# A change to a kernel

A Trainium2 kernel in raw Bass for eight cores. Each change is traced through the code before it is run; then its result is given, and at the end why.

## The inputs

From the reference program:

~~~python
kernel_name = 'mk_recurrent_d1_jaxref_1024_9d6f33'
def setup_inputs(seed: int = 0):
    np.random.seed(seed)
    _w = jnp.asarray
    def _L0_attn_setup():
        import jax, jax.numpy as jnp
        import numpy as np
        D_MODEL = 1024
        N_HEADS = 16
        D_K = D_MODEL // N_HEADS
        THETA = 10000.0
        EPS = 1e-08
        def _apply_rope(t):
            s = t.shape[-2]
            pos = jnp.arange(s, dtype=jnp.float32)
            kidx = jnp.arange(D_K // 2, dtype=jnp.float32)
            ang = pos[:, None] / THETA ** (2.0 * kidx / D_K)
            cos, sin = (jnp.cos(ang), jnp.sin(ang))
            x1 = t[..., 0::2]
            x2 = t[..., 1::2]
            r1 = cos * x1 - sin * x2
            r2 = sin * x1 + cos * x2
            return jnp.stack([r1, r2], axis=-1).reshape(t.shape)
        def _my_softmax(x, axis):
            m = jnp.max(x, axis=axis, keepdims=True)
            e = jnp.exp(x - m)
            return e / (jnp.sum(e, axis=axis, keepdims=True) + EPS)
        key = jax.random.key(seed)
        ks = jax.random.split(key, 9)
        B, S = (4, 2048)
        x = jax.random.normal(ks[0], (B, S, D_MODEL), dtype=jnp.float32)
        scale = 0.02
        Wq = jax.random.normal(ks[1], (D_MODEL, D_MODEL), dtype=jnp.float32) * scale
        Wk = jax.random.normal(ks[2], (D_MODEL, D_MODEL), dtype=jnp.float32) * scale
        Wv = jax.random.normal(ks[3], (D_MODEL, D_MODEL), dtype=jnp.float32) * scale
        Wo = jax.random.normal(ks[4], (D_MODEL, D_MODEL), dtype=jnp.float32) * scale
        bq = jax.random.normal(ks[5], (D_MODEL,), dtype=jnp.float32) * scale
        bk = jax.random.normal(ks[6], (D_MODEL,), dtype=jnp.float32) * scale
        bv = jax.random.normal(ks[7], (D_MODEL,), dtype=jnp.float32) * scale
        bo = jax.random.normal(ks[8], (D_MODEL,), dtype=jnp.float32) * scale
        return {'x': x, 'Wq': Wq, 'bq': bq, 'Wk': Wk, 'bk': bk, 'Wv': Wv, 'bv': bv, 'Wo': Wo, 'bo': bo}
    _L0_attn_in = _L0_attn_setup()
    def _L0_ffn_setup():
        import jax, jax.numpy as jnp
        import numpy as np
        DIM = 1024
        HIDDEN = 3072
        SCALE = 1.0 / 127.0
        def _dequant(w_int, dtype):
            return w_int.astype(dtype) * jnp.asarray(SCALE, dtype)
        key = jax.random.key(seed)
        k_x, k_g, k_u, k_d = jax.random.split(key, 4)
        x = jax.random.normal(k_x, (4, 2048, DIM), dtype=jnp.float32)
        w_gate = jax.random.randint(k_g, (HIDDEN, DIM), -127, 128, dtype=jnp.int32)
        w_up = jax.random.randint(k_u, (HIDDEN, DIM), -127, 128, dtype=jnp.int32)
        w_down = jax.random.randint(k_d, (DIM, HIDDEN), -127, 128, dtype=jnp.int32)
        return {'x': x, 'w_gate': w_gate, 'w_up': w_up, 'w_down': w_down}
    _L0_ffn_in = _L0_ffn_setup()
    _d = {
        "L0_attn_x": _L0_attn_in["x"],
        "L0_attn_Wq": _L0_attn_in["Wq"],
        "L0_attn_bq": _L0_attn_in["bq"],
        "L0_attn_Wk": _L0_attn_in["Wk"],
        "L0_attn_bk": _L0_attn_in["bk"],
        "L0_attn_Wv": _L0_attn_in["Wv"],
        "L0_attn_bv": _L0_attn_in["bv"],
        "L0_attn_Wo": _L0_attn_in["Wo"],
        "L0_attn_bo": _L0_attn_in["bo"],
        "L0_ffn_w_gate": _L0_ffn_in["w_gate"],
        "L0_ffn_w_up": _L0_ffn_in["w_up"],
        "L0_ffn_w_down": _L0_ffn_in["w_down"],
    }
    _x0 = _d["L0_attn_x"]
    _d["L0_attn_x"] = jax.random.normal(jax.random.fold_in(jax.random.key(seed), 1), (8, 4096, 1024), dtype=_x0.dtype)
    del _x0
    return _d
~~~

## The kernel

This version passes the check below. Parts that the changes do not touch are left out, as marked.

~~~python
import contextlib
import numpy as np
import ml_dtypes
import concourse.bass as bass
import concourse.mybir as mybir
from concourse.bass_utils import run_bass_kernel_spmd
F32 = mybir.dt.float32
BF16 = mybir.dt.bfloat16
I32 = mybir.dt.int32
AF = mybir.ActivationFunctionType
ALU = mybir.AluOpType
D = 1024
NH = 16
DK = 64
NG = 8
HID = 3072
NHC = HID // 128
NDC = D // 128
NWT = 2 * NHC + 3 * NDC
SWAP = [(i + 16) % 32 for i in range(32)]
def key_tiles(it, i):
    if i < 4 * it:
        return [(i, 512, 0, 0)]
    return {0: [(4 * it, 512, 0, 0)],
            1: [(4 * it + 1, 384, 128, 0), (4 * it + 3, 128, 384, 384)],
            2: [(4 * it + 2, 256, 256, 0)]}[i - 4 * it]
def context_blocks(it):
    if it == 0:
        return [(5, [0, 1, 2])]
    return ([(5, [0, 1, 2, 3])] + [(i + 3, [i, i + 1]) for i in range(4, 4 * it, 2)]
            + [(4 * it + 4, [4 * it, 4 * it + 1, 4 * it + 2])])
class Plan:
    def __init__(self, nIT):
        self.nIT = nIT
        self.steps = [(g, it, i) for g in range(NG) for it in range(nIT) for i in range(4 * it + 3)]
        self.n = len(self.steps)
        self.first = {}
        for s, (g, it, i) in enumerate(self.steps):
            if i == 0:
                self.first[g, it] = s
        self.halves, self.half_at, self.freed, self.group_end, self.end_slot = [], {}, {}, {}, {}
        for g in range(NG):
            for it in range(nIT):
                blocks = context_blocks(it)
                b = self.first[g, it]
                for n, (slot, steps) in enumerate(blocks):
                    for second in range(2):
                        self.half_at.setdefault(b + slot + second, []).append(len(self.halves))
                        self.halves.append(([b + i for i in steps], second, n == 0, n == len(blocks) - 1))
                    for i in steps:
                        self.freed[b + i] = len(self.halves)
                self.group_end[self.group_index(g, it)] = len(self.halves)
                self.end_slot.setdefault(b + slot + 1, []).append(self.group_index(g, it))
        self.last_slot = max(self.half_at)
        self.first_slot = -16
        self._order(nIT)
        self._place(nIT)
    def group_index(self, g, it):
        return g * self.nIT + it
    def _order(self, nIT):
        f = [("T", 0, 0, 0), ("T", 0, 0, 1),
             ("P", 0, 0, 0), ("T", 0, 1, 0), ("V", 0, 0, 0), ("T", 0, 1, 1), ("V", 0, 0, 1),
             ("P", 0, 1, 0), ("V", 0, 1, 0), ("V", 0, 1, 1)]
        for tt in range(2, nIT):
            f += [("T", 0, tt, 0), ("T", 0, tt, 1),
                  ("P", 0, tt, 0), ("V", 0, tt, 0), ("V", 0, tt, 1)]
        for g in range(1, NG):
            for tt in range(nIT):
                f += [("P", g, tt, 0)]
                if g % 2 == 0:
                    f += [("V", g // 2, tt, 0), ("V", g // 2, tt, 1)]
        self.fill = f
        self.at = {k: n for n, k in enumerate(f)}
        self.rope_at = {}
        for n, (kind, g, tt, _) in enumerate(f):
            if kind == "P":
                self.rope_at["Q", g, tt] = len(self.rope_at)
                self.rope_at["K", g, tt] = len(self.rope_at)
    def _place(self, nIT):
        cost = {"T": 16 * 64, "P": 16 * 216, "V": 16 * 108}
        due, early = [], []
        for kind, g, tt, part in self.fill:
            if kind == "V":
                due.append(self.first[2 * g, tt] - 5)
                early.append(self.first[2 * g - 1, 0] + 6 if g > 0 else -99)
            elif kind == "T":
                due.append(self.first[0, tt] - 12)
                early.append(-99)
            else:
                due.append(self.first[g, tt] - 9)
                early.append(self.first[g - 1, 0] if g > 0 else -99)
        run = 1 << 30
        for k in reversed(range(len(due))):
            run = min(run, due[k])
            due[k] = run
        self.fill_units, self.fill_done, self.t_slot = {}, {}, {}
        n = 0
        for s in (-10, -9, -8, -7, -6, -5, -4, -3):
            self._put(n, s)
            n += 1
        pe = {}
        for s, (g, it, i) in enumerate(self.steps):
            ns = sum(w for _, w, _, _ in key_tiles(it, i)) * 216 // 512
            pe[s - 1] = pe.get(s - 1, 0) + ns
        for slot, ks in self.half_at.items():
            for k in ks:
                for p in self.halves[k][0]:
                    _, it, i = self.steps[p]
                    pe[slot] = pe.get(slot, 0) + sum(w for _, w, _, _ in key_tiles(it, i)) * 216 // 512
        done_units = 0
        acc = 0.0
        ended = -9
        for s in range(0, self.n):
            level, need, base, t = 0.0, 0.0, 0.0, s
            for k in range(n, len(self.fill)):
                need += cost[self.fill[k][0]] * ((16 - done_units) / 16 if k == n else 1.0)
                while t <= max(due[k], s):
                    base += pe.get(t, 0)
                    t += 1
                level = max(level, (need + base) / (t - s))
            acc += level - pe.get(s, 0)
            while n < len(self.fill) and acc > 0 and early[n] <= s and (ended < s - 1 or s < due[n] + 2 < 45 and self.fill[n][0] != "T"):
                acc -= cost[self.fill[n][0]] / 16
                done_units += 1
                self.fill_units[s] = self.fill_units.get(s, 0) + 1
                if done_units == 8 and s > 40:
                    break
                if done_units == 16:
                    self.fill_done.setdefault(s, []).append(n)
                    ended = s
                    if self.fill[n][0] == "T":
                        self._tokens(n, s)
                    n, done_units = n + 1, 0
            if n == len(self.fill) or early[n] > s:
                acc = 0.0
            acc = min(max(acc, -800.0), 2400.0)
        assert n == len(self.fill), (n, len(self.fill))
    def _put(self, n, s):
        self.fill_units[s] = 16
        self.fill_done[s] = [n]
        if self.fill[n][0] == "T":
            self._tokens(n, s)
    def _tokens(self, n, s):
        for k in range(2):
            self.t_slot[4 * self.fill[n][2] + 2 * self.fill[n][3] + k] = s
def build_program(S):
    nIT = S // 512
    nRT = S // 128
    nJT = S // 128
    plan = Plan(nIT)
    NSTEP = plan.n
    NGRP = NG * nIT
    NFILL = len(plan.fill)
    NROPE = len(plan.rope_at)
    SLOTS = range(plan.first_slot, plan.last_slot + 4)
    nc = bass.Bass("TRN2", target_bir_lowering=False)
    xin = nc.dram_tensor("x", [S, D], F32, kind="ExternalInput").ap()
    wq_l = nc.dram_tensor("wq_l", [NG, 128, D], F32, kind="ExternalInput").ap()
    wk_l = nc.dram_tensor("wk_l", [NG, 128, D], F32, kind="ExternalInput").ap()
    wv_l = nc.dram_tensor("wv_l", [NG // 2, 128, 2 * D], F32, kind="ExternalInput").ap()
    wo_l = nc.dram_tensor("wo_l", [128, NDC * D], F32, kind="ExternalInput").ap()
    bq_l = nc.dram_tensor("bq_l", [128, NG], F32, kind="ExternalInput").ap()
    bk_l = nc.dram_tensor("bk_l", [128, NG], F32, kind="ExternalInput").ap()
    bo_l = nc.dram_tensor("bo_l", [128, NDC], F32, kind="ExternalInput").ap()
    bv_l = nc.dram_tensor("bv_l", [1, D], F32, kind="ExternalInput").ap()
    ctab_d = nc.dram_tensor("ctab", [128, S], BF16, kind="ExternalInput").ap()
    stab_d = nc.dram_tensor("stab", [128, S], BF16, kind="ExternalInput").ap()
    tri_d = nc.dram_tensor("tri", [128, 256], BF16, kind="ExternalInput").ap()
    id_d = nc.dram_tensor("ident", [128, 128], BF16, kind="ExternalInput").ap()
    wf_l = nc.dram_tensor("wf_l", [NWT, 128, D], I32, kind="ExternalInput").ap()
    wsc = nc.dram_tensor("wsc", [NWT, 128, D], BF16, kind="Internal").ap()
    ctx_d = nc.dram_tensor("ctx_d", [nIT, 128, NG, 512], BF16, kind="Internal").ap()
    out_d = nc.dram_tensor("out", [S, D], F32, kind="ExternalOutput").ap()
    stack = contextlib.ExitStack()
    with stack:
        sb = lambda name, shape, dt: stack.enter_context(nc.sbuf_tensor(name, shape, dt)).ap()
        sem = lambda name: stack.enter_context(nc.semaphore(name))
        xnT = sb("xnT", [128, NDC * S], BF16)
        tabs = sb("tabs", [128, 2 * S], BF16)
        QK = sb("QK", [128, 10 * 512 + 2 * S], BF16)
        VT = sb("VT", [128, 3 * nJT * 192], BF16)
        PR = sb("PR", [128, 8 * 1024], BF16)
# ... lines 183 to 188 left out
        tri = sb("tri_s", [128, 256], BF16)
        idn = sb("id_s", [128, 128], BF16)
        bqs = sb("bqs", [128, NG], F32)
        bks = sb("bks", [128, NG], F32)
        bos = sb("bos", [128, NDC], F32)
        lnst = sb("lnst", [128, 24], F32)
        lnag = sb("lnag", [128, 4 * 2], F32)
        lnlg = sb("lnlg", [128, 4], F32)
        lnsc = sb("lnsc", [128, 4], F32)
        lnbi = sb("lnbi", [128, 4], F32)
        rden = sb("rden", [128, 16], F32)
        epsv = sb("epsv", [128, 1], F32)
        ctab, stab = tabs[:, 0:S], tabs[:, S:2 * S]
        Qs = [QK[:, i * 512:(i + 1) * 512] for i in range(10)]
        Ks = [QK[:, 5120 + i * S:5120 + (i + 1) * S] for i in range(2)]
        Vs = [VT[:, i * nJT * 192:(i + 1) * nJT * 192] for i in range(3)]
        P = [PR[:, i * 1024:(i + 1) * 1024] for i in range(8)]
# ... lines 206 to 210 left out
        xl = ([lnx[:, i * 2048:(i + 1) * 2048].bitcast(F32) for i in range(3)]
              + [Vs[2][:, i * 2048:(i + 1) * 2048].bitcast(F32) for i in range(3)])
        xnb = [lnx[:, 6144 + i * 1024:6144 + (i + 1) * 1024] for i in range(3)]
        UA, UB, TD, RB = [nrm[:, i * 1024:(i + 1) * 1024].bitcast(F32) for i in range(4)]
        cb = [cbs[:, i * 512:(i + 1) * 512] for i in range(2)]
        NW = 9
        W = [lnx[:, i * 1024:(i + 1) * 1024] for i in range(NW)]
# ... lines 218 to 224 left out
        SS = stack.enter_context(nc.psum_tensor("SS", [128, 2048], F32)).ap()
        CC = stack.enter_context(nc.psum_tensor("CC", [128, 1024], F32)).ap()
        FF = stack.enter_context(nc.psum_tensor("FF", [128, 1024], F32)).ap()
        Sl = [SS[:, i * 1024:(i + 1) * 1024] for i in range(2)]
        C = [CC[:, i * 512:(i + 1) * 512] for i in range(2)]
        F = [FF[:, i * 512:(i + 1) * 512] for i in range(2)]
        F_bf = [f.bitcast(BF16) for f in F]
        bank = F + [SS[:, i * 512:(i + 1) * 512] for i in range(4)]
        tpb = [c.bitcast(BF16) for c in C]
        s_id, s_tab, s_small, s_one = sem("s_id"), sem("s_tab"), sem("s_small"), sem("s_one")
        s_wq, s_wk = [sem("s_wq0"), sem("s_wq1")], [sem("s_wk0"), sem("s_wk1")]
        s_wv = sem("s_wv")
        s_x = [sem(f"s_x{i}") for i in range(6)]
        s_bn, s_aggr, s_lnl, s_rstd = sem("s_bn"), sem("s_aggr"), sem("s_lnl"), sem("s_rstd")
        s_nmr, s_xnb = sem("s_nmr"), sem("s_xnb")
        s_fhalf, s_fill, s_fev = sem("s_fhalf"), sem("s_fill"), sem("s_fev")
        s_rsh, s_rcos, s_rsin, s_rope = sem("s_rsh"), sem("s_rcos"), sem("s_rsin"), sem("s_rope")
        s_qk, s_exp, s_mask = sem("s_qk"), sem("s_exp"), sem("s_mask")
# ... lines 243 to 262 left out
        def masks_before(g, it):
            return plan.group_index(g, it) * 3
        with nc.Block() as block:
            @block.gpsimd
            def _(pool):
                pool.dma_start(out=wq_s[0], in_=wq_l[0]).then_inc(s_wq[0], 16)
                pool.dma_start(out=wk_s[0], in_=wk_l[0]).then_inc(s_wk[0], 16)
                pool.memset(epsv, 1e-5).then_inc(s_one, 1)
                pool.dma_start(out=wv_s, in_=wv_l[0]).then_inc(s_wv, 16)
                pool.memset(V4[0][:, :, 1, :], 1.0).then_inc(s_one, 1)
                pool.memset(V4[1][:, :, 1, :], 1.0).then_inc(s_one, 1)
                pool.dma_start(out=wq_s[1], in_=wq_l[1]).then_inc(s_wq[1], 16)
                pool.dma_start(out=wk_s[1], in_=wk_l[1]).then_inc(s_wk[1], 16)
                pool.wait_ge(s_xnb, nRT)
                pool.memset(V4[2][:, :, 1, :], 1.0).then_inc(s_one, 1)
                conv = list(range(NWT))
                for g in range(NG):
# ... lines 280 to 283 left out
                    if g % 2 == 0 and g + 2 < NG:
                        pool.wait_ge(s_fill, 2 * plan.at["V", g // 2, nIT - 1, 1] + 2)
                        pool.dma_start(out=wv_s, in_=wv_l[g // 2 + 1]).then_inc(s_wv, 16)
                    if g + 2 < NG:
                        pool.wait_ge(s_fill, 2 * plan.at["P", g, nIT - 1, 0] + 2)
                        pool.dma_start(out=wq_s[g % 2], in_=wq_l[g + 2]).then_inc(s_wq[g % 2], 16)
                        pool.dma_start(out=wk_s[g % 2], in_=wk_l[g + 2]).then_inc(s_wk[g % 2], 16)
                pool.wait_ge(s_rope, NROPE)
                pool.dma_start(out=wo_s, in_=wo_l).then_inc(s_wo, 16)
                def load_context(t):
                    G = (NG - 1) * nIT + t
                    pool.wait_ge(s_cst[t % 2], 16 * (G // 2 + 1))
                    if t == 0:
                        pool.wait_ge(s_fill, 2 * NFILL)
                    elif t == 1:
                        pool.wait_ge(s_ctx, 2 * plan.group_end[NGRP - 1])
                    else:
                        pool.wait_ge(s_o, NDC * (t - 1))
                    pool.dma_start(out=ctile[t % 2], in_=ctx_d[t].rearrange("p g c -> p (g c)")).then_inc(s_ct[t % 2], 16)
                def load_x(rt):
                    if rt >= 6:
                        pool.wait_ge(s_st[rt % 6], 16 * (rt // 6))
                    pool.dma_start(out=xr[rt % 6], in_=xin[rt * 128:(rt + 1) * 128, :]).then_inc(s_xr[rt % 6], 16)
# ... lines 307 to 321 left out
                for i in range(6):
                    pool.wait_ge(s_st[i], 16 * len(range(i, nRT, 6)))
            @block.sync
            def _(sp):
                def load_x(rt):
                    if rt >= 6:
                        sp.wait_ge(s_xnb, rt - 5)
                    sp.dma_start(out=xl[rt % 6], in_=xin[rt * 128:(rt + 1) * 128, :]).then_inc(s_x[rt % 6], 16)
                def load_weight(n):
                    if n >= NW:
                        sp.wait_ge(s_wdone, n - NW + 1)
                    sp.dma_start(out=W[n % NW], in_=wsc[n % NWT]).then_inc(s_w[n % NW], 16)
                sp.dma_start(out=idn, in_=id_d).then_inc(s_id, 16)
                for rt in range(4):
                    load_x(rt)
                for dst, src in ((tri, tri_d), (bqs, bq_l), (bks, bk_l), (bos, bo_l),
                                 (bvb, bv_l.broadcast_to([128, D]))):
                    sp.dma_start(out=dst, in_=src).then_inc(s_small, 16)
                sp.dma_start(out=ctab, in_=ctab_d).then_inc(s_tab, 16)
                sp.dma_start(out=stab, in_=stab_d).then_inc(s_tab, 16)
                load_x(4)
                load_x(5)
                for s in SLOTS:
                    for n in plan.fill_done.get(s, []):
                        kind, g, tt, half = plan.fill[n]
                        for rt in range(4 * tt + 2 * half + 6, 4 * tt + 2 * half + 8):
                            if kind == "T" and rt < nRT:
                                load_x(rt)
                    for G in plan.end_slot.get(s - 2, []):
                        g, it = divmod(G, nIT)
                        sp.wait_ge(s_cn, 2 * G + 2)
                        sp.dma_start(out=ctx_d[it][:, g, :], in_=cb[G % 2]).then_inc(s_cst[G % 2], 16)
                    if s == NSTEP - 30:
                        sp.wait_ge(s_conv, 16 * NWT)
                        sp.wait_ge(s_fill, 2 * plan.at["T", 0, nIT - 1, 1] + 2)
                        for n in range(NW):
                            load_weight(n)
# ... lines 359 to 361 left out
            def _(pe):
                def half_rows(h, out, w, x, start, stop):
                    r = slice(64 * h, 64 * h + 64)
                    return pe.matmul(out, w[r], x[r], start=start, stop=stop, skip_group_check=True,
                                     tile_position=(64 * h, 0))
                def fill():
                    halves_done = 0
                    for n, (kind, g, tt, half) in enumerate(plan.fill):
                        if n >= 1:
                            pe.wait_ge(s_fev, 2 * n)
                        rt = 4 * tt + 2 * half
                        if kind == "T":
                            for k in range(2):
                                pe.wait_ge(s_xnb, rt + k + 1)
                                for d in range(NDC):
                                    mm = pe.transpose(F_bf[k][:, d * 128:(d + 1) * 128],
                                                      xnb[(rt + k) % 3][:, d * 128:(d + 1) * 128], idn)
                                    if d == NDC - 1:
                                        mm.then_inc(s_fill, 1)
                                    yield
                            continue
                        if g == 0:
                            pe.wait_ge(s_fev, 2 * plan.at["T", 0, tt, 1] + 2)
                        if kind == "V":
                            pe.wait_ge(s_wv, 16 * (g + 1))
                        else:
                            pe.wait_ge(s_wq[g % 2], 16 * (g // 2 + 1))
                            pe.wait_ge(s_wk[g % 2], 16 * (g // 2 + 1))
                        for second in range(2):
                            if second:
                                halves_done += 2
                                pe.wait_ge(s_fhalf, halves_done)
                            for d in range(NDC):
# ... lines 395 to 405 left out
                                if d == NDC - 1:
                                    m0.then_inc(s_fill if second else s_fhalf, 1)
                                    m1.then_inc(s_fill if second else s_fhalf, 1)
                                yield
                pe.wait_ge(s_id, 16)
                filler = fill()
                for s in SLOTS:
                    if 0 <= s + 1 < NSTEP:
                        g, it, i = plan.steps[s + 1]
                        if s + 1 >= 2:
                            pe.wait_ge(s_exp, s)
                        if i == 0:
                            pe.wait_ge(s_rope, plan.rope_at["Q", g, it] + 1)
# ... lines 419 to 433 left out
                    for k in plan.half_at.get(s, []):
                        ps, second, first, last = plan.halves[k]
                        g, it, _ = plan.steps[ps[0]]
                        G = plan.group_index(g, it)
                        if k > 0:
                            pe.wait_ge(s_ctx, 2 * k)
                        pe.wait_ge(s_exp, ps[-1] + 1)
                        if first and not second and G > 0:
                            pe.wait_ge(s_cev, 2 * G)
                        if first and it == 0:
                            pe.wait_ge(s_one, 4 if g == 2 else 3)
                        if last:
                            pe.wait_ge(s_mask, masks_before(g, it) + 3)
                            pe.wait_ge(s_fev, 2 * plan.at["V", g // 2, it, 1] + 2)
                        for p in ps:
                            i = plan.steps[p][2]
                            for j, w, r, off in key_tiles(it, i):
                                for h in range(2):
                                    mm = half_rows(h ^ second, C[h][:, r:r + w],
                                                   Vs[g % 3][:, j * 192 + 64 * h:j * 192 + 64 * h + 128],
                                                   P[p % 8][:, h * 512 + off:h * 512 + off + w],
# ... lines 455 to 457 left out
                def group_bank(n):
                    if n < 2:
                        pe.wait_ge(s_fev, 2 * NFILL)
                    elif n < 6:
                        pe.wait_ge(s_exp, NSTEP)
                    else:
                        t, k = divmod(n - 6, 64)
# ... lines 465 to 473 left out
                def output_transposes(rt):
                    pe.wait_ge(s_prod, NDC * (rt // 4 + 1))
                    if rt >= 2:
                        pe.wait_ge(s_add, rt - 1)
                    else:
                        pe.wait_ge(s_cev, 2 * NGRP)
                    for o in range(NDC):
                        tp = pe.transpose(tpb[rt % 2][:, o * 128:(o + 1) * 128],
                                          prod[:, o * 512 + (rt % 4) * 128:o * 512 + (rt % 4) * 128 + 128], idn)
                    tp.then_inc(s_tp, 1)
# ... lines 484 to 521 left out
            def _(act):
                act.wait_ge(s_one, 1)
                rt_at = {}
                for rt, s in plan.t_slot.items():
                    rt_at.setdefault(s, []).append(rt)
                for s in SLOTS:
                    for rt in rt_at.get(s + 4, []):
                        q = rt % 4
                        act.wait_ge(s_aggr, rt + 1)
                        act.activation(lnlg[:, q:q + 1], lnag[:, 2 * q + 1:2 * q + 2], AF.Ln,
                                       bias=epsv).then_inc(s_lnl, 1)
                        act.wait_ge(s_lnl, rt + 1)
                        act.activation(lnsc[:, q:q + 1], lnlg[:, q:q + 1], AF.Exp, scale=-0.5).then_inc(s_rstd, 1)
                    for rt in rt_at.get(s + 2, []):
                        act.wait_ge(s_nmr, rt + 1)
                        if rt >= 3:
                            act.wait_ge(s_fill, 2 * plan.at["T", 0, (rt - 3) // 4, (rt - 3) % 4 // 2] + (rt - 3) % 2 + 1)
                        act.activation(xnb[rt % 3], xl[rt % 6], AF.Identity, bias=lnbi[:, rt % 4:rt % 4 + 1],
                                       scale=lnsc[:, rt % 4:rt % 4 + 1]).then_inc(s_xnb, 1)
                    if 0 <= s < NSTEP:
                        g, it, i = plan.steps[s]
                        act.wait_ge(s_qk, 2 * s + 2)
                        if s >= 8:
                            act.wait_ge(s_ctx, 2 * plan.freed[s - 8])
                        w = 256 if i == 4 * it + 2 else 512
                        act.activation(P3[s % 8][:, :, 0:w], Sl3[s % 2][:, :, 0:w], AF.Exp,
                                       scale=0.125).then_inc(s_exp, 1)
                for t in range(nIT):
                    for hc in range(NHC):
                        n = NHC * t + hc
                        act.wait_ge(s_wdone, NWT * t + 2 * hc + 1)
                        if n >= 4:
                            act.wait_ge(s_h, n - 3)
                        elif n == 0:
                            act.wait_ge(s_ctx, 2 * plan.group_end[NGRP - 1])
                        act.activation(sgr[n % 4], bank[(64 * t + 2 * hc) % 6], AF.Silu,
                                       scale=1.0 / 127.0).then_inc(s_sg, 1)
                    for oc in range(NDC):
                        n = NDC * t + oc
                        act.wait_ge(s_wdone, NWT * t + 2 * NHC + 3 * oc + 3)
                        if n >= 4:
                            act.wait_ge(s_prod, n - 3)
                        else:
                            act.wait_ge(s_rope, NROPE)
                        act.activation(gdn[n % 4], bank[(64 * t + 49 + 2 * oc) % 6], AF.Silu,
                                       scale=1.0 / (127.0 * 127.0)).then_inc(s_g2, 1)
            @block.vector
            def _(dve):
                rt_at = {}
                for rt, s in plan.t_slot.items():
                    rt_at.setdefault(s, []).append(rt)
                def mask(s):
                    g, it, i = plan.steps[s]
                    p = P3[s % 8]
                    dve.wait_ge(s_exp, s + 1)
                    m = dve.tensor_mul(p[:, :, 0:128], p[:, :, 0:128], tri3)
                    if i == 4 * it + 1:
                        m = dve.tensor_mul(p[:, :, 384:512], p[:, :, 384:512], tri3)
                    m.then_inc(s_mask, 1)
                def context_evict(G):
                    if G > 0:
                        dve.wait_ge(s_cn, 2 * G)
                    for h, u in ((0, UA), (1, UB)):
                        dve.wait_ge(s_ctx, 2 * plan.group_end[G])
                        dve.tensor_copy(u, C[h]).then_inc(s_cev, 1)
                def normalize(G):
                    dve.wait_ge(s_cev, 2 * G + 2)
                    dve.transpose(TD[0:64, :], UA[64:128, :]).then_inc(s_den, 1)
                    dve.transpose(TD[64:128, :], UB[0:64, :]).then_inc(s_den, 1)
                    dve.wait_ge(s_den, 2 * G + 2)
                    dve.reciprocal(rden, TD3[:, :, 0]).then_inc(s_rec, 1)
                    dve.wait_ge(s_rec, G + 1)
                    dve.transpose(RB3, rden.unsqueeze(2).broadcast_to([128, 16, 32])).then_inc(s_rb, 1)
                    dve.wait_ge(s_rb, G + 1)
                    if G >= 2:
                        dve.wait_ge(s_cst[G % 2], 16 * (G // 2))
                    dve.tensor_mul(cb[G % 2][0:64, :], UA[0:64, :], RB[0:64, :]).then_inc(s_cn, 1)
                    dve.tensor_mul(cb[G % 2][64:128, :], UB[64:128, :], RB[64:128, :]).then_inc(s_cn, 1)
                def fill_evict(n):
                    kind, g, tt, half = plan.fill[n]
                    dve.wait_ge(s_fill, 2 * n + 2)
                    if kind == "T":
                        for k in range(2):
                            dve.tensor_copy(xnT4[:, :, 4 * tt + 2 * half + k, :],
                                            F_bf[k].rearrange("p (a c) -> p a c", a=NDC, c=128)).then_inc(s_fev, 1)
                    elif kind == "V":
                        ps = FF.rearrange("p (r z g h c) -> p r z g h c", r=2, z=2, g=2, h=2, c=64)[:, :, 0]
                        for gi in range(2):
                            v = 2 * g + gi
                            if tt == 0 and half == 0 and v >= 3:
                                dve.wait_ge(s_ctx, 2 * plan.group_end[(v - 2) * nIT - 1])
                            bias = bvb[:, v * 128:(v + 1) * 128].rearrange("p (h c) -> p h c", h=2, c=64)
                            dve.tensor_add(V4[v % 3][:, 4 * tt + 2 * half:4 * tt + 2 * half + 2, 0:3:2, :],
                                           ps[:, :, gi, :, :],
                                           bias.unsqueeze(1).broadcast_to([128, 2, 2, 64])).then_inc(s_fev, 1)
                    else:
                        for k, (what, bias) in enumerate((("Q", bqs), ("K", bks))):
                            m = plan.rope_at[what, g, tt]
                            if m >= 2:
                                dve.wait_ge(s_rope, m - 1)
                            dve.tensor_scalar(qe[m % 2], F[k], bias[:, g:g + 1], None, ALU.add).then_inc(s_fev, 1)
                def rope(what, n):
                    _, g, tt, _ = plan.fill[n]
                    m = plan.rope_at[what, g, tt]
                    cols = slice(tt * 512, tt * 512 + 512)
                    if what == "Q":
                        G = plan.group_index(g, tt)
                        dst = Qs[G % 10]
                        if G >= 10:
                            og, ot = divmod(G - 10, nIT)
                            dve.wait_ge(s_qk, 2 * (plan.first[og, ot] + 4 * ot + 3))
                    else:
                        dst = Ks[g % 2][:, cols]
                        if g >= 2:
                            dve.wait_ge(s_qk, 2 * plan.first[g - 1, 0])
                    dve.wait_ge(s_fev, 2 * n + (1 if what == "Q" else 2))
                    dve.stream_shuffle(qs[m % 2], qe[m % 2], SWAP).then_inc(s_rsh, 1)
                    dve.tensor_mul(dst, qe[m % 2], ctab[:, cols]).then_inc(s_rcos, 1)
                    dve.wait_ge(s_rsh, m + 1)
                    dve.tensor_mul(qs[m % 2], qs[m % 2], stab[:, cols]).then_inc(s_rsin, 1)
                    dve.wait_ge(s_rcos, m + 1)
                    dve.wait_ge(s_rsin, m + 1)
                    dve.tensor_add(dst, dst, qs[m % 2]).then_inc(s_rope, 1)
                def ln_stats(rt):
                    q = rt % 4
                    st = lnst[:, 12 * (rt % 2):12 * (rt % 2) + 12]
                    dve.wait_ge(s_x[rt % 6], 16 * (rt // 6 + 1))
                    dve.bn_stats(st[:, 0:6], xl[rt % 6][:, 0:512]).then_inc(s_bn, 1)
                    dve.bn_stats(st[:, 6:12], xl[rt % 6][:, 512:1024]).then_inc(s_bn, 1)
                    dve.wait_ge(s_bn, 2 * rt + 2)
                    dve.bn_aggr(lnag[:, 2 * q:2 * q + 2], st).then_inc(s_aggr, 1)
                def ln_shift(rt):
                    q = rt % 4
                    dve.wait_ge(s_rstd, rt + 1)
                    dve.scalar_tensor_tensor(lnbi[:, q:q + 1], lnag[:, 2 * q:2 * q + 1], -1.0, lnsc[:, q:q + 1],
                                             ALU.mult, ALU.mult).then_inc(s_nmr, 1)
                for s in SLOTS:
                    if 0 <= s < NSTEP and plan.steps[s][2] >= 4 * plan.steps[s][1]:
                        mask(s)
                    for G in plan.end_slot.get(s, []):
                        context_evict(G)
                    for n in plan.fill_done.get(s, []):
                        if n == plan.at["P", 0, 0, 0]:
                            dve.wait_ge(s_small, 80)
                            dve.wait_ge(s_one, 3)
                        fill_evict(n)
                    for rt in rt_at.get(s + 3, []):
                        ln_shift(rt)
                    for rt in rt_at.get(s + 5, []):
                        ln_stats(rt)
                    for n in plan.fill_done.get(s - 1, []):
                        if plan.fill[n][0] == "P":
                            if n == plan.at["P", 0, 0, 0]:
                                dve.wait_ge(s_tab, 32)
                            rope("Q", n)
                    for n in plan.fill_done.get(s - 2, []):
                        if plan.fill[n][0] == "P":
                            rope("K", n)
                    for G in plan.end_slot.get(s - 1, []):
                        normalize(G)
                def output_add(rt):
                    dve.wait_ge(s_tp, rt + 1)
                    dve.wait_ge(s_xr[rt % 6], 16 * (rt // 6 + 1))
                    dve.tensor_add(xr[rt % 6], xr[rt % 6], tpb[rt % 2]).then_inc(s_add, 1)
# ... lines 686 to 706 left out
def _perm():
    idx = np.zeros(D, dtype=np.int64)
    for h in range(NH):
        for r in range(DK):
            idx[h * DK + r] = h * DK + 2 * (16 * (r // 32) + r % 16) + (r % 32) // 16
    return idx
# ... lines 713 to 719 left out
    def lay(w, n, width):
        return np.ascontiguousarray(
            w.reshape(n, width, NDC, 128).transpose(0, 3, 2, 1)).reshape(n, 128, NDC * width)
# ... lines 723 to 739 left out
    sp = np.sin(ang).T.astype(np.float32)
# ... lines 741 to 748 left out
def kernel(L0_attn_x, L0_attn_Wq, L0_attn_bq, L0_attn_Wk, L0_attn_bk, L0_attn_Wv,
           L0_attn_bv, L0_attn_Wo, L0_attn_bo, L0_ffn_w_gate, L0_ffn_w_up,
           L0_ffn_w_down):
    x = np.asarray(L0_attn_x, dtype=np.float32)
    Bn, S, _ = x.shape
    shared = _host_prep(S, L0_attn_Wq, L0_attn_bq, L0_attn_Wk, L0_attn_bk,
                        L0_attn_Wv, L0_attn_bv, L0_attn_Wo, L0_attn_bo,
                        L0_ffn_w_gate, L0_ffn_w_up, L0_ffn_w_down)
    nc = build_program(S)
    in_maps = [dict(shared, x=np.ascontiguousarray(x[b])) for b in range(Bn)]
    res = run_bass_kernel_spmd(nc, in_maps, core_ids=list(range(Bn)))
    return np.stack([res.results[b]["out"] for b in range(Bn)], 0)
~~~

## The check

Each version is built for the chip and then run in the instruction-level simulator with its race detector on. The run must end, and the outputs must be finite and agree with the reference within bounds. A version can fail by a data race, a semaphore race, a deadlock, NaN or inf, wrong values, a read of memory that it has not written, or a refusal by the build. The simulator fills memory that was never written with NaN and refuses most reads of bytes that still belong to an earlier tile.

## Change 1, to the kernel above

~~~diff
--- before.py
+++ after.py
@@ -52,9 +52,10 @@
                 self.group_end[self.group_index(g, it)] = len(self.halves)
                 self.end_slot.setdefault(b + slot + 1, []).append(self.group_index(g, it))
         self.last_slot = max(self.half_at)
-        self.first_slot = -16
+        self.first_slot = -18
         self._order(nIT)
         self._place(nIT)
+        self._vector_jobs(nIT)
     def group_index(self, g, it):
         return g * self.nIT + it
     def _order(self, nIT):
@@ -87,7 +88,7 @@
                 due.append(self.first[0, tt] - 12)
                 early.append(-99)
             else:
-                due.append(self.first[g, tt] - 9)
+                due.append(self.first[g, tt] - (9 if (g, tt) < (0, 4) else 14))
                 early.append(self.first[g - 1, 0] if g > 0 else -99)
         run = 1 << 30
         for k in reversed(range(len(due))):
@@ -119,7 +120,7 @@
                     t += 1
                 level = max(level, (need + base) / (t - s))
             acc += level - pe.get(s, 0)
-            while n < len(self.fill) and acc > 0 and early[n] <= s and (ended < s - 1 or s < due[n] + 2 < 45 and self.fill[n][0] != "T"):
+            while n < len(self.fill) and acc > 0 and early[n] <= s and (ended < s - (2 if s > 45 else 1) or s < due[n] + 2 < 45 and self.fill[n][0] != "T"):
                 acc -= cost[self.fill[n][0]] / 16
                 done_units += 1
                 self.fill_units[s] = self.fill_units.get(s, 0) + 1
@@ -135,6 +136,52 @@
                 acc = 0.0
             acc = min(max(acc, -800.0), 2400.0)
         assert n == len(self.fill), (n, len(self.fill))
+    def _vector_jobs(self, nIT):
+        cost = {"Q": [700, 420, 420, 530], "N": [710, 710, 360, 815, 860, 690]}
+        cost["K"] = cost["Q"]
+        arrive, must = [], []
+        for s, l in self.fill_done.items():
+            for n in l:
+                kind, g, tt, _ = self.fill[n]
+                if kind == "P":
+                    nxt = [k for k in range(n + 1, len(self.fill)) if self.fill[k][0] == "P"]
+                    end = min([q - 1 for q, d in self.fill_done.items() if nxt and nxt[0] in d]
+                              + [self.first[g, tt] - 2])
+                    arrive += [(s + 1, 0, n, "Q", end), (s + 1, 0, n, "K", end)]
+        ends = {G: s for s, l in self.end_slot.items() for G in l}
+        for G, s in ends.items():
+            arrive.append((s + 1, 1, G, "N", ends.get(G + 1, 1 << 30) - 1))
+        arrive.sort(key=lambda a: (a[0], a[1], a[2], a[3] != "Q"))
+        self.jobs = [(kind, n) for _, _, n, kind, _ in arrive]
+        self.jobs_ops, self.norm_slot = {}, {}
+        fixed = {}
+        for s, l in self.fill_done.items():
+            for n in l:
+                fixed[s] = fixed.get(s, 0) + {"T": 1400, "P": 1500, "V": 840}[self.fill[n][0]]
+        for rt, s in self.t_slot.items():
+            fixed[s - 8] = fixed.get(s - 8, 0) + 1600
+            fixed[s - 4] = fixed.get(s - 4, 0) + 150
+        for s in ends.values():
+            fixed[s] = fixed.get(s, 0) + 1400
+        for s, (g, it, i) in enumerate(self.steps):
+            if i >= 4 * it:
+                fixed[s] = fixed.get(s, 0) + 300
+        k, op, credit = 0, 0, 0.0
+        for s in range(self.first_slot, self.last_slot + 12):
+            credit = min(max(credit + 1000 - fixed.get(s, 0), -1000), 600)
+            urgent = max([q for q in range(k, len(arrive)) if arrive[q][4] <= s and arrive[q][0] <= s], default=-1)
+            while k < len(arrive) and arrive[k][0] <= s and (credit > 0 or k <= urgent):
+                credit -= cost[arrive[k][3]][op]
+                self.jobs_ops[s] = self.jobs_ops.get(s, 0) + 1
+                op += 1
+                if op == len(cost[arrive[k][3]]):
+                    if arrive[k][3] == "N":
+                        self.norm_slot[arrive[k][2]] = s
+                    k, op = k + 1, 0
+        assert k == len(arrive), (k, len(arrive))
+        self.store_at = {}
+        for G, s in self.norm_slot.items():
+            self.store_at.setdefault(s + 1, []).append(G)
     def _put(self, n, s):
         self.fill_units[s] = 16
         self.fill_done[s] = [n]
@@ -152,7 +199,7 @@
     NGRP = NG * nIT
     NFILL = len(plan.fill)
     NROPE = len(plan.rope_at)
-    SLOTS = range(plan.first_slot, plan.last_slot + 4)
+    SLOTS = range(plan.first_slot, plan.last_slot + 14)
     nc = bass.Bass("TRN2", target_bir_lowering=False)
     xin = nc.dram_tensor("x", [S, D], F32, kind="ExternalInput").ap()
     wq_l = nc.dram_tensor("wq_l", [NG, 128, D], F32, kind="ExternalInput").ap()
@@ -192,10 +239,10 @@
         bks = sb("bks", [128, NG], F32)
         bos = sb("bos", [128, NDC], F32)
         lnst = sb("lnst", [128, 24], F32)
-        lnag = sb("lnag", [128, 4 * 2], F32)
-        lnlg = sb("lnlg", [128, 4], F32)
-        lnsc = sb("lnsc", [128, 4], F32)
-        lnbi = sb("lnbi", [128, 4], F32)
+        lnag = sb("lnag", [128, nRT * 2], F32)
+        lnlg = sb("lnlg", [128, nRT], F32)
+        lnsc = sb("lnsc", [128, nRT], F32)
+        lnbi = sb("lnbi", [128, nRT], F32)
         rden = sb("rden", [128, 16], F32)
         epsv = sb("epsv", [128, 1], F32)
         ctab, stab = tabs[:, 0:S], tabs[:, S:2 * S]
@@ -231,7 +278,8 @@
         F_bf = [f.bitcast(BF16) for f in F]
         bank = F + [SS[:, i * 512:(i + 1) * 512] for i in range(4)]
         tpb = [c.bitcast(BF16) for c in C]
-        s_id, s_tab, s_small, s_one = sem("s_id"), sem("s_tab"), sem("s_small"), sem("s_one")
+        s_id, s_tab, s_tab2 = sem("s_id"), sem("s_tab"), sem("s_tab2")
+        s_small, s_one = sem("s_small"), sem("s_one")
         s_wq, s_wk = [sem("s_wq0"), sem("s_wq1")], [sem("s_wk0"), sem("s_wk1")]
         s_wv = sem("s_wv")
         s_x = [sem(f"s_x{i}") for i in range(6)]
@@ -271,6 +319,7 @@
                 pool.dma_start(out=wv_s, in_=wv_l[0]).then_inc(s_wv, 16)
                 pool.memset(V4[0][:, :, 1, :], 1.0).then_inc(s_one, 1)
                 pool.memset(V4[1][:, :, 1, :], 1.0).then_inc(s_one, 1)
+                pool.wait_ge(s_exp, 4)
                 pool.dma_start(out=wq_s[1], in_=wq_l[1]).then_inc(s_wq[1], 16)
                 pool.dma_start(out=wk_s[1], in_=wk_l[1]).then_inc(s_wk[1], 16)
                 pool.wait_ge(s_xnb, nRT)
@@ -337,17 +386,19 @@
                 for dst, src in ((tri, tri_d), (bqs, bq_l), (bks, bk_l), (bos, bo_l),
                                  (bvb, bv_l.broadcast_to([128, D]))):
                     sp.dma_start(out=dst, in_=src).then_inc(s_small, 16)
-                sp.dma_start(out=ctab, in_=ctab_d).then_inc(s_tab, 16)
-                sp.dma_start(out=stab, in_=stab_d).then_inc(s_tab, 16)
+                for dst, src in ((ctab, ctab_d), (stab, stab_d)):
+                    sp.dma_start(out=dst[:, 0:1024], in_=src[:, 0:1024]).then_inc(s_tab, 16)
                 load_x(4)
                 load_x(5)
+                for dst, src in ((ctab, ctab_d), (stab, stab_d)):
+                    sp.dma_start(out=dst[:, 1024:S], in_=src[:, 1024:S]).then_inc(s_tab2, 16)
                 for s in SLOTS:
                     for n in plan.fill_done.get(s, []):
                         kind, g, tt, half = plan.fill[n]
                         for rt in range(4 * tt + 2 * half + 6, 4 * tt + 2 * half + 8):
                             if kind == "T" and rt < nRT:
                                 load_x(rt)
-                    for G in plan.end_slot.get(s - 2, []):
+                    for G in plan.store_at.get(s, []):
                         g, it = divmod(G, nIT)
                         sp.wait_ge(s_cn, 2 * G + 2)
                         sp.dma_start(out=ctx_d[it][:, g, :], in_=cb[G % 2]).then_inc(s_cst[G % 2], 16)
@@ -380,11 +431,11 @@
                                         mm.then_inc(s_fill, 1)
                                     yield
                             continue
-                        if g == 0:
+                        if g == 0 and kind == "P":
                             pe.wait_ge(s_fev, 2 * plan.at["T", 0, tt, 1] + 2)
-                        if kind == "V":
+                        if kind == "V" and tt == 0 and half == 0:
                             pe.wait_ge(s_wv, 16 * (g + 1))
-                        else:
+                        if kind == "P" and tt == 0:
                             pe.wait_ge(s_wq[g % 2], 16 * (g // 2 + 1))
                             pe.wait_ge(s_wk[g % 2], 16 * (g // 2 + 1))
                         for second in range(2):
@@ -437,14 +488,16 @@
                         G = plan.group_index(g, it)
                         if k > 0:
                             pe.wait_ge(s_ctx, 2 * k)
-                        pe.wait_ge(s_exp, ps[-1] + 1)
-                        if first and not second and G > 0:
+                        if not second and not last:
+                            pe.wait_ge(s_exp, ps[-1] + 1)
+                        if not second and first and G > 0:
                             pe.wait_ge(s_cev, 2 * G)
-                        if first and it == 0:
+                        if not second and first and it == 0 and g in (0, 2):
                             pe.wait_ge(s_one, 4 if g == 2 else 3)
-                        if last:
+                        if not second and last:
                             pe.wait_ge(s_mask, masks_before(g, it) + 3)
-                            pe.wait_ge(s_fev, 2 * plan.at["V", g // 2, it, 1] + 2)
+                            if g % 2 == 0:
+                                pe.wait_ge(s_fev, 2 * plan.at["V", g // 2, it, 1] + 2)
                         for p in ps:
                             i = plan.steps[p][2]
                             for j, w, r, off in key_tiles(it, i):
@@ -525,8 +578,8 @@
                 for rt, s in plan.t_slot.items():
                     rt_at.setdefault(s, []).append(rt)
                 for s in SLOTS:
-                    for rt in rt_at.get(s + 4, []):
-                        q = rt % 4
+                    for rt in rt_at.get(s + 5, []):
+                        q = rt
                         act.wait_ge(s_aggr, rt + 1)
                         act.activation(lnlg[:, q:q + 1], lnag[:, 2 * q + 1:2 * q + 2], AF.Ln,
                                        bias=epsv).then_inc(s_lnl, 1)
@@ -536,12 +589,12 @@
                         act.wait_ge(s_nmr, rt + 1)
                         if rt >= 3:
                             act.wait_ge(s_fill, 2 * plan.at["T", 0, (rt - 3) // 4, (rt - 3) % 4 // 2] + (rt - 3) % 2 + 1)
-                        act.activation(xnb[rt % 3], xl[rt % 6], AF.Identity, bias=lnbi[:, rt % 4:rt % 4 + 1],
-                                       scale=lnsc[:, rt % 4:rt % 4 + 1]).then_inc(s_xnb, 1)
+                        act.activation(xnb[rt % 3], xl[rt % 6], AF.Identity, bias=lnbi[:, rt:rt + 1],
+                                       scale=lnsc[:, rt:rt + 1]).then_inc(s_xnb, 1)
                     if 0 <= s < NSTEP:
                         g, it, i = plan.steps[s]
                         act.wait_ge(s_qk, 2 * s + 2)
-                        if s >= 8:
+                        if s >= 8 and (s == 8 or plan.freed[s - 8] > plan.freed[s - 9]):
                             act.wait_ge(s_ctx, 2 * plan.freed[s - 8])
                         w = 256 if i == 4 * it + 2 else 512
                         act.activation(P3[s % 8][:, :, 0:w], Sl3[s % 2][:, :, 0:w], AF.Exp,
@@ -587,16 +640,22 @@
                 def normalize(G):
                     dve.wait_ge(s_cev, 2 * G + 2)
                     dve.transpose(TD[0:64, :], UA[64:128, :]).then_inc(s_den, 1)
+                    yield
                     dve.transpose(TD[64:128, :], UB[0:64, :]).then_inc(s_den, 1)
+                    yield
                     dve.wait_ge(s_den, 2 * G + 2)
                     dve.reciprocal(rden, TD3[:, :, 0]).then_inc(s_rec, 1)
+                    yield
                     dve.wait_ge(s_rec, G + 1)
                     dve.transpose(RB3, rden.unsqueeze(2).broadcast_to([128, 16, 32])).then_inc(s_rb, 1)
+                    yield
                     dve.wait_ge(s_rb, G + 1)
                     if G >= 2:
                         dve.wait_ge(s_cst[G % 2], 16 * (G // 2))
                     dve.tensor_mul(cb[G % 2][0:64, :], UA[0:64, :], RB[0:64, :]).then_inc(s_cn, 1)
+                    yield
                     dve.tensor_mul(cb[G % 2][64:128, :], UB[64:128, :], RB[64:128, :]).then_inc(s_cn, 1)
+                    yield
                 def fill_evict(n):
                     kind, g, tt, half = plan.fill[n]
                     dve.wait_ge(s_fill, 2 * n + 2)
@@ -636,14 +695,23 @@
                             dve.wait_ge(s_qk, 2 * plan.first[g - 1, 0])
                     dve.wait_ge(s_fev, 2 * n + (1 if what == "Q" else 2))
                     dve.stream_shuffle(qs[m % 2], qe[m % 2], SWAP).then_inc(s_rsh, 1)
+                    yield
+                    if g == 0 and tt in (0, 2):
+                        dve.wait_ge(s_tab2 if tt else s_tab, 32)
                     dve.tensor_mul(dst, qe[m % 2], ctab[:, cols]).then_inc(s_rcos, 1)
+                    yield
                     dve.wait_ge(s_rsh, m + 1)
                     dve.tensor_mul(qs[m % 2], qs[m % 2], stab[:, cols]).then_inc(s_rsin, 1)
+                    yield
                     dve.wait_ge(s_rcos, m + 1)
                     dve.wait_ge(s_rsin, m + 1)
                     dve.tensor_add(dst, dst, qs[m % 2]).then_inc(s_rope, 1)
+                    yield
+                def jobs():
+                    for kind, n in plan.jobs:
+                        yield from normalize(n) if kind == "N" else rope(kind, n)
                 def ln_stats(rt):
-                    q = rt % 4
+                    q = rt
                     st = lnst[:, 12 * (rt % 2):12 * (rt % 2) + 12]
                     dve.wait_ge(s_x[rt % 6], 16 * (rt // 6 + 1))
                     dve.bn_stats(st[:, 0:6], xl[rt % 6][:, 0:512]).then_inc(s_bn, 1)
@@ -651,34 +719,27 @@
                     dve.wait_ge(s_bn, 2 * rt + 2)
                     dve.bn_aggr(lnag[:, 2 * q:2 * q + 2], st).then_inc(s_aggr, 1)
                 def ln_shift(rt):
-                    q = rt % 4
+                    q = rt
                     dve.wait_ge(s_rstd, rt + 1)
                     dve.scalar_tensor_tensor(lnbi[:, q:q + 1], lnag[:, 2 * q:2 * q + 1], -1.0, lnsc[:, q:q + 1],
                                              ALU.mult, ALU.mult).then_inc(s_nmr, 1)
+                job = jobs()
                 for s in SLOTS:
-                    if 0 <= s < NSTEP and plan.steps[s][2] >= 4 * plan.steps[s][1]:
-                        mask(s)
-                    for G in plan.end_slot.get(s, []):
-                        context_evict(G)
+                    for rt in rt_at.get(s + 4, []):
+                        ln_shift(rt)
                     for n in plan.fill_done.get(s, []):
                         if n == plan.at["P", 0, 0, 0]:
                             dve.wait_ge(s_small, 80)
                             dve.wait_ge(s_one, 3)
                         fill_evict(n)
-                    for rt in rt_at.get(s + 3, []):
-                        ln_shift(rt)
-                    for rt in rt_at.get(s + 5, []):
+                    for rt in rt_at.get(s + 8, []):
                         ln_stats(rt)
-                    for n in plan.fill_done.get(s - 1, []):
-                        if plan.fill[n][0] == "P":
-                            if n == plan.at["P", 0, 0, 0]:
-                                dve.wait_ge(s_tab, 32)
-                            rope("Q", n)
-                    for n in plan.fill_done.get(s - 2, []):
-                        if plan.fill[n][0] == "P":
-                            rope("K", n)
-                    for G in plan.end_slot.get(s - 1, []):
-                        normalize(G)
+                    for _ in range(plan.jobs_ops.get(s, 0)):
+                        next(job)
+                    if 0 <= s < NSTEP and plan.steps[s][2] >= 4 * plan.steps[s][1]:
+                        mask(s)
+                    for G in plan.end_slot.get(s, []):
+                        context_evict(G)
                 def output_add(rt):
                     dve.wait_ge(s_tp, rt + 1)
                     dve.wait_ge(s_xr[rt % 6], 16 * (rt // 6 + 1))
~~~

### Trace

1. Hunks in order.
 - Plan: `first_slot` becomes -18. P dues change from `-9` to `-14` from (0,4) on. Fill spacing is wider after slot 45. `_vector_jobs` builds `jobs`, `jobs_ops`, `norm_slot`, `store_at`.
 - SLOTS ends 10 later. `lnag`, `lnlg`, `lnsc`, `lnbi` grow to one entry per row tile.
 - New `s_tab2`; each rope table loads in two column parts. Pool waits `s_exp` 4 before the `wq_s[1]` load.
 - SP stores contexts by `store_at`.
 - PE drops repeated waits on `s_fev`, `s_wv`, `s_wq`, `s_exp`, `s_one`, `s_mask`.
 - ACT: Ln moves to t-5, and repeated `s_ctx` waits are skipped.
 - DVE: `normalize` and `rope` become generators; stats at t-8, shift at t-4; mask and context_evict move to the slot's end.

2. Numbers with S=4096: nIT=8, nRT=32, group length 136, first[0,it] = 0,3,10,21,36,55,78,105. Prologue fills: T -10, T -9, P -8, T -7, V -6, T -5, V -4, P -3.

3. Does the first statistic fall inside SLOTS? Row tiles 0,1 have t=-10, so `rt_at.get(s + 8)` fires at -18, the first slot. Ln is at -15, shift at -14, xnb at -12. All are covered.

4. Can earlier stats block DVE on a load that needs DVE's own shift? `ln_stats(6)` runs at -13 and needs load 6, which waits `s_xnb` 1. That needs shift(0) on DVE at -14, which is earlier. xnb(1) is at ACT -12, whose Ln of tiles 4,5 needs stats at -15, also earlier.
 In the main part, V(0,1,·) end near 0 and 2 and T(0,2,·) near 4 and 6. Tile 14 has t near 16: stats near 8, needing xnb(8) at ACT slot 2. In general rt and rt-6 are three T fills apart. Each T needs `ended < s - 1`, so they are at least 6 slots apart, and ACT slot t(rt-6)-2 is no later than DVE slot t(rt)-8. xnb of an odd tile also waits for the preceding T on PE, at most that same slot, whose own predecessor was evicted earlier. No cycle.

5. Statistics storage: with leads of 8 and 4 slots, four entries could be overwritten. `q = rt` now gives each tile its own column, and ACT uses `lnbi[:, rt:rt + 1]`. `lnst` keeps its two halves, written in the same DVE sequence. The growth is 224 + 3*112 = 560 bytes per partition. Several SBUF allocations are left out, so a total cannot be formed.

6. Do generators and counts agree? `normalize` yields six times, against six costs; `rope` yields four times, against four costs. Each `next` stops just after an operation, so StopIteration is not reached. Jobs end at last_slot+11 at most, stores at last_slot+12, and SLOTS reaches last_slot+13. The final N arrives at last_slot+1 and needs about five slots of credit.

7. Can `context_evict(G)` wait on `s_cn` 2G before normalize(G-1) is issued? DVE would wait for itself. The job has end = ends[G]-1, and `urgent` forces every job through it by that slot, whatever the credit. Ends are 6, 12, 23, ...; the smallest gap, from it=7 to the next group's it=0, is 37-33=4. Arrival at 34 precedes urgency at 36. Evict comes after jobs in its slot anyway. Closed by `credit > 0 or k <= urgent`.

8. Can `fill_evict` of P wait on an unissued rope? It waits `s_rope` m-1, so the previous P's Q and K must be done. Their end is the next P's slot minus 1, and they arrive one slot after their fill, so P fills must be two slots apart. The first two are -8 and -3. In group 0 there are T fills between P fills. Later the spacing is at least three, because the exemption needs `due[n] + 2 < 45`. This also protects `qe[m % 2]` and `qs[m % 2]`. Sorting puts Q before K and earlier fills first, matching `rope_at` numbering.

9. Does PE wait for rope too early? A tight case is P(0,2) at slot 8. Arrival is 9 and end is 8, so all eight operations are forced at DVE slot 9, while PE slot 9 issues step 10's QK. DVE's earlier mask(8) needs exp 8 from QK at PE slot 7; mask(9) now follows the jobs. P(0,3) near 18 serves QK at slot 20; P(0,4) near 28 serves 35. After 45 each fill may take four slots: V5,V5,T6,T6,P6 needs about 20 slots before 78. An even group's 24 fills need 96 of 136 slots. The assertion on fills is met by the same count.
 Rope Q also waits for G-10's QK. P(g,7) would have to run before relative slot 78 to matter; the fills' share of the level (roughly 300 ns per slot) places it well past 100. No cycle.

10. Stores: SP waits `s_cn` 2G+2 one slot after the last multiply, and normalize(G+2) waits `s_cst`. SP's x loads in those slots depend on earlier ACT slots. At NSTEP-30 SP waits on conversion; that Pool wait is partly left out, and nothing printed makes it depend on a context store.

11. Tables: tt 0 and 1 read columns 0:1024, guarded by `s_tab` 32; tt 2 waits `s_tab2` 32 for 1024:S before its first multiply. Both waits are for full totals of 2*16, which the Trainium skill's DMA page requires before data counts as landed. Later tt and g follow in the same DVE order.

12. Dropped PE waits.
 - `s_exp` on a last block: steps 4it..4it+2 are all masked; DVE waits `s_exp` s+1 before each mask, and PE waits `s_mask` +3. Ordered through DVE.
 - Second halves follow first halves on PE, covering `s_cev` and `s_exp`.
 - V fills of group 0 always follow P of the same tt, which kept the T wait.
 - Weight waits remain at each group's first P and first V.
 - `s_one` at g 0 covers slots 0 and 1 of V, at g 2 slot 2.
 - Odd g reuses V(g//2,it), waited for in the preceding even group.

13. ACT's `plan.freed[s - 8] > plan.freed[s - 9]`: `freed` is non-decreasing across blocks and groups, so an equal value was already waited for on ACT. P buffers stay protected.

14. Pool's `s_exp` 4 needs steps 0 to 3, which use only `wq_s[0]`, `wk_s[0]`, P(0,0) and P(0,1). `s_one` 3 is already given before that wait, so DVE is not held. `memset(V4[2])` still follows `s_xnb` nRT.

15. No fault found. The riskiest point is DVE self-waiting on `s_cn` and `s_rope`, closed by the `urgent` line; stats leading the loads is closed by T spacing. Remaining doubt lies in left-out SBUF allocations and exact plan slots. The forecast is a pass.

Verdict before the run: it passes the check (chance of passing: 86 in 100).

### Result

The version passed the check.

## Why change 1 passed

A near version failed with a data race:

~~~text
RaceCondition: Single-core race (core 0)
WRITE(lnag) without proper synchronization with prior op READ(lnag) which is Activation instruction #1, but this WRITE is only synchronized with Activation instructions through #0.
Prior Instruction I-22570 : ACT Activation out=[dt.float32@lnlg_set:[[4, 128], [1, 1]]] in=[dt.float32@lnag_set+1:[[8, 128], [1, 1]], dt.float32@epsv_set:[[1, 128], [1, 1]], 1, 0] func=ActivationFunctionType.Ln  update:S[s_lnl]++1
Current Instruction I-26210 : DVE BNStatsAggregate out=[dt.float32@lnag_set:[[8, 128], [1, 2]]] in=[dt.float32@lnst_set:[[24, 128], [1, 12]]]  update:S[s_aggr]++1
~~~

From that version to this one (the hunks that bear on the fault; one other is left out):

~~~diff
--- before.py
+++ after.py
@@ -240,8 +240,8 @@
         bos = sb("bos", [128, NDC], F32)
         lnst = sb("lnst", [128, 24], F32)
-        lnag = sb("lnag", [128, 4 * 2], F32)
-        lnlg = sb("lnlg", [128, 4], F32)
-        lnsc = sb("lnsc", [128, 4], F32)
-        lnbi = sb("lnbi", [128, 4], F32)
+        lnag = sb("lnag", [128, nRT * 2], F32)
+        lnlg = sb("lnlg", [128, nRT], F32)
+        lnsc = sb("lnsc", [128, nRT], F32)
+        lnbi = sb("lnbi", [128, nRT], F32)
         rden = sb("rden", [128, 16], F32)
         epsv = sb("epsv", [128, 1], F32)
@@ -580,5 +580,5 @@
                 for s in SLOTS:
                     for rt in rt_at.get(s + 5, []):
-                        q = rt % 4
+                        q = rt
                         act.wait_ge(s_aggr, rt + 1)
                         act.activation(lnlg[:, q:q + 1], lnag[:, 2 * q + 1:2 * q + 2], AF.Ln,
@@ -590,6 +590,6 @@
                         if rt >= 3:
                             act.wait_ge(s_fill, 2 * plan.at["T", 0, (rt - 3) // 4, (rt - 3) % 4 // 2] + (rt - 3) % 2 + 1)
-                        act.activation(xnb[rt % 3], xl[rt % 6], AF.Identity, bias=lnbi[:, rt % 4:rt % 4 + 1],
-                                       scale=lnsc[:, rt % 4:rt % 4 + 1]).then_inc(s_xnb, 1)
+                        act.activation(xnb[rt % 3], xl[rt % 6], AF.Identity, bias=lnbi[:, rt:rt + 1],
+                                       scale=lnsc[:, rt:rt + 1]).then_inc(s_xnb, 1)
                     if 0 <= s < NSTEP:
                         g, it, i = plan.steps[s]
@@ -712,5 +712,5 @@
                         yield from normalize(n) if kind == "N" else rope(kind, n)
                 def ln_stats(rt):
-                    q = rt % 4
+                    q = rt
                     st = lnst[:, 12 * (rt % 2):12 * (rt % 2) + 12]
                     dve.wait_ge(s_x[rt % 6], 16 * (rt // 6 + 1))
@@ -720,5 +720,5 @@
                     dve.bn_aggr(lnag[:, 2 * q:2 * q + 2], st).then_inc(s_aggr, 1)
                 def ln_shift(rt):
-                    q = rt % 4
+                    q = rt
                     dve.wait_ge(s_rstd, rt + 1)
                     dve.scalar_tensor_tensor(lnbi[:, q:q + 1], lnag[:, 2 * q:2 * q + 1], -1.0, lnsc[:, q:q + 1],
~~~

The place most likely to break is the layer-norm scratch. The change moves `ln_stats` on DVE from `rt_at.get(s + 5, [])` to `rt_at.get(s + 8, [])`, while ACT's Ln goes to t-5 and `ln_shift` to t-4. Statistics now run further ahead of their readers, and `ln_stats` waits only on `s_x` and `s_bn`, never on ACT's read of `lnag`.

With `q = rt % 4`, `bn_aggr` for row tile 4 or 5 rewrites the column of tile 0 or 1. Tiles 4 and 5 have t = -7, so they are written at DVE slot -15, before `ln_shift` of tiles 0 and 1 at slot -14 gives DVE its first `s_rstd` wait.

The near version's message shows this conflict: a DVE BNStatsAggregate write of `lnag` against ACT's Ln read, Activation #1, with DVE ordered only through #0. The read at `lnag_set+1` and the write at `lnag_set` are both in column pair 0, and tile 0's Ln is the first activation in ACT's loop, so the pair is tiles 0 and 4. `q = rt` with `lnag` as `[128, nRT * 2]` gives each tile its own columns, so no column is rewritten.

In the kernel before the change, stats ran at t-5 and `ln_shift` at t-3. There, the `s_rstd` wait for tiles 0 and 1 (slot -13) preceded the stats of tiles 4 and 5 (slot -12). The rule comes from the message: a write on one engine needs a synchronized order after another engine's earlier read of the same bytes.

On a chip. No chip run of this version is shown, and a pass in the simulator leaves that open.

The trace in hindsight. The forecast was right. Step 5 decided it: four entries could be overwritten, and `q = rt` separates them.

Step 9's slots stand: the loop issues `steps[s + 1]` at slot s, so step 8's QK is at slot 7 and step 10's at slot 9, and `_place`, with one fill every two slots there, puts P(0,2), P(0,3) and P(0,4) at 8, 18 and 28. The four slots per fill after 45 follow from the wider `ended` test and the break at `done_units == 8`. Its 300 ns share of the level and its place for P(g,7) past 100 are estimates. Step 4's T slots follow from `_place` too.

Step 5 also left the SBUF total open; the pass settles that the build accepts it. The pass also settles that these plan slots do not deadlock in the simulator. Steps 5 and 10 rested partly on left-out lines.

To carry over. When a change moves a producer further ahead of its reader on another engine, recheck every rotating buffer between them: the old depth may have been safe only through a wait the producer used to pass first.
